# A change to a kernel

A Trainium2 kernel in raw Bass. Each change is traced through the code before it is run; then its result is given, and at the end why.

## The inputs

From the reference program:

~~~python
kernel_name = 'mk_gnn_preln_d1_gnn_r8_98e71b'
_drawn_inputs = setup_inputs
def setup_inputs(seed: int=0):
    np.random.seed(seed)
    _w = jnp.asarray
    def _rec_inputs():
        import jax
        import jax.numpy as jnp
        _gk = jax.random.key(seed)
        x = -0.0005121 + 1.001 * jax.random.normal(jax.random.fold_in(_gk, 1), (12500, 64), jnp.float32)
        _s = jax.random.randint(jax.random.fold_in(_gk, 2), (100000,), 0, 12500, jnp.int32)
        _d = jax.random.randint(jax.random.fold_in(_gk, 3), (100000,), 0, 12500, jnp.int32)
        _loop = jnp.arange(12500, dtype=jnp.int32)
        src = jnp.concatenate([_s, _d, _loop])
        dst = jnp.concatenate([_d, _s, _loop])
        _o = jnp.argsort(dst, stable=True)
        src = src[_o]
        dst = dst[_o]
        edge_weight1 = jax.random.uniform(jax.random.fold_in(_gk, 12), (212500, 1), jnp.float32, 0.0, 0.999999)
        return (x, src, dst, edge_weight1)
    x, src, dst, edge_weight1 = _rec_inputs()
    def _L0_gnn_setup():
        import jax, jax.numpy as jnp
        import numpy as np
        N_NODES = 6250
        N_EDGES = 100000
        NODE_NF = 64
        HIDDEN_NF = 128
        def _linear_params(key, fan_in, fan_out):
            kw, kb = jax.random.split(key)
            bound = 1.0 / np.sqrt(fan_in)
            W = jax.random.uniform(kw, (fan_in, fan_out), minval=-bound, maxval=bound, dtype=jnp.float32)
            b = jax.random.uniform(kb, (fan_out,), minval=-bound, maxval=bound, dtype=jnp.float32)
            return (W, b)
        key = jax.random.key(seed)
        ks = jax.random.split(key, 8)
        h = jax.random.normal(ks[0], (N_NODES, NODE_NF), dtype=jnp.float32)
        row = jax.random.randint(ks[1], (N_EDGES,), 0, N_NODES)
        col = jax.random.randint(ks[2], (N_EDGES,), 0, N_NODES)
        dist = jax.random.uniform(ks[3], (N_EDGES, 1), dtype=jnp.float32)
        eW1, eb1 = _linear_params(ks[4], 2 * NODE_NF + 1, HIDDEN_NF)
        eW2, eb2 = _linear_params(ks[5], HIDDEN_NF, HIDDEN_NF)
        nW1, nb1 = _linear_params(ks[6], HIDDEN_NF + NODE_NF, HIDDEN_NF)
        nW2, nb2 = _linear_params(ks[7], HIDDEN_NF, NODE_NF)
        return {'h': h, 'row': row, 'col': col, 'dist': dist, 'eW1': eW1, 'eb1': eb1, 'eW2': eW2, 'eb2': eb2, 'nW1': nW1, 'nb1': nb1, 'nW2': nW2, 'nb2': nb2}
    _L0_gnn_all = _L0_gnn_setup()
    _L0_gnn_in = {k: v for k, v in _L0_gnn_all.items() if k in ('eW1', 'eb1', 'eW2', 'eb2', 'nW1', 'nb1', 'nW2', 'nb2')}
    del _L0_gnn_all
    return {'x': x, 'src': src, 'dst': dst, 'edge_weight1': edge_weight1, 'L0_gnn_eW1': _L0_gnn_in['eW1'], 'L0_gnn_eb1': _L0_gnn_in['eb1'], 'L0_gnn_eW2': _L0_gnn_in['eW2'], 'L0_gnn_eb2': _L0_gnn_in['eb2'], 'L0_gnn_nW1': _L0_gnn_in['nW1'], 'L0_gnn_nb1': _L0_gnn_in['nb1'], 'L0_gnn_nW2': _L0_gnn_in['nW2'], 'L0_gnn_nb2': _L0_gnn_in['nb2']}
def setup_inputs(seed=0):
    import zlib
    import numpy as np
    out = dict(_drawn_inputs(seed))
    spreads = {}
    factors = {'edge_weight1': 43.543, 'L0_gnn_eb1': 2.706, 'L0_gnn_nb1': 4.602}
    for name, (base, spread) in spreads.items():
        noise = np.random.default_rng([zlib.crc32(name.encode()), seed]).standard_normal(out[name].shape)
        drawn = base * np.exp(spread * noise) if base else spread * noise
        out[name] = jnp.asarray(drawn.astype(out[name].dtype))
    for name, factor in factors.items():
        out[name] = (out[name] * factor).astype(out[name].dtype)
    return out
~~~

## The kernel

This version passes the check below. Parts that the changes do not touch are left out, as marked.

~~~python
import concourse.bass as bass
from concourse import mybir
from contextlib import ExitStack
N, NF, HF = 12500, 64, 128
E = 212500
P = 128
NB = (N + P - 1) // P
NPAD = NB * P
LAST = N - (NB - 1) * P
NBIN = NB + 1
C = 1664
LASTC = E - (P - 1) * C
GC = 4
SC = 32
NS = C // SC
LR = 2
R = 1 << LR
CHB = (SC * P + NBIN * (R - 1)) // (R * P) + 1
# ... lines 19 to 26 stand in the diff
BIGR = 8192
OFFC = BIGR >> (7 + LR) << LR
HC = SC // 2
def ge(eng, sem, val):
    if not isinstance(val, int) or val > 0:
        eng.wait_ge(sem, val)
def gnn(nc, x, src, dst, ew, eW1, eb1, eW2, eb2, nW1, nb1, nW2, nb2, out):
    fp32, bf16, i32 = mybir.dt.float32, mybir.dt.bfloat16, mybir.dt.int32
    ALU, ACT, AX = mybir.AluOpType, mybir.ActivationFunctionType, mybir.AxisListType
    ds = bass.ds
    rec_d = nc.dram_tensor("rec_d", (TRASH + NS * CH, R * 4), i32).ap()
    rows_d = rec_d[0:TRASH, :].rearrange("c (r w) -> (c r) w", w=4)
    q_d = nc.dram_tensor("q_d", (NPAD, HF), fp32).ap()
    hT_d = nc.dram_tensor("hT_d", (NF, NPAD), fp32).ap()
    with ExitStack() as ctx:
        def sb(name, shape, dt):
            return ctx.enter_context(nc.sbuf_tensor(name, shape, dt))
# ... lines 44 to 46 left out
        iob = sb("iob", [P, P], bf16)
        pidx = sb("pidx", [P, 1], fp32)
        identf = sb("identf", [P, P], fp32)
        identb = sb("identb", [P, P], bf16)
# ... lines 51 to 57 left out
        hpi = sb("hpi", [P, 2], i32)
        W1ab = sb("W1ab", [NF, 2, HF], fp32)
        c_bc = sb("c_bc", [P, HF], fp32)
        b2_bc = sb("b2_bc", [P, HF], fp32)
        b2s = sb("b2s", [P, 3, HF], bf16)
        b2r = sb("b2r", [P, HF], fp32)
        msk = sb("msk", [P, 3], fp32)
        B2 = sb("B2", [P, U, HF], bf16)
        W2 = sb("W2", [HF, HF], fp32)
        eb1c = sb("eb1c", [HF, 1], fp32)
        nb1c = sb("nb1c", [HF, 1], fp32)
        nW1a = sb("nW1a", [NF, HF], fp32)
        nW1b = sb("nW1b", [HF, HF], fp32)
        nW2s = sb("nW2s", [HF, NF], fp32)
        nb2_bc = sb("nb2_bc", [P, NF], fp32)
        P3all = sb("P3", [P, 3 * NPAD], bf16)
        P3 = [P3all[:, q * NPAD:(q + 1) * NPAD] for q in range(3)]
        XA = P3all[:, 0:2 * NB * NF].bitcast(fp32).rearrange("p (b f) -> p b f", f=NF)
        HA = P3all[0:NF, 2 * NB * NF:2 * NB * NF + 2 * NPAD].bitcast(fp32)
        BIG = sb("BIG", [P, NPAD], fp32)
        AGG = BIG
# ... lines 79 to 81 left out
        SRC = part(2 * C, C).bitcast(i32)
        DST = part(3 * C, C).bitcast(i32)
        AO = [part(2 * C + k * GC * P, GC * P).rearrange("p (c a) -> p c a", a=P) for k in range(4)]
# ... lines 85 to 90 left out
        T32 = part(o1, C).bitcast(i32)
        AB = [part(o1 + k * GC * P, GC * P).rearrange("p (c a) -> p c a", a=P) for k in range(2)]
        o1 += 2 * GC * P
        OREC = o1
        REC = [part(o1 + k * CW * 4, CW * 4).bitcast(i32) for k in range(4)]
        o1 += 16 * CW
        HOT = SC * NBIN
        OHA = part(NPAD - HOT, HOT).bitcast(bf16)
        assert max(o1, 4 * C + 16 * CW + C) <= NPAD - HOT
        OHS = sb("OHS", [P, 2 * HOT], bf16)
        OH = [t.rearrange("p (r u b) -> p r u b", r=4, b=NBIN) for t in (OHA, OHS[:, :])]
# ... lines 102 to 114 left out
        BT = sb("BT", [1, NT], i32)
        BK = sb("BK", [P, C], bf16)
        GA = sb("GA", [P, 4 * U * HF], fp32)
        used = [0]
        def ga(shape, dt):
            o, used[0] = used[0], used[0] + shape[1]
            assert used[0] <= 4 * U * HF
# ... lines 122 to 125 left out
        LB = [ga([P, P], fp32) for j in range(2)]
        nI = ga([P, NS], i32)
# ... lines 128 to 137 left out
        IDX = [ga([P, CHB], i32) for k in range(4)]
        cl = ga([P, 8], fp32)
        cli = ga([P, 1], i32)
# ... lines 141 to 144 left out
        PI = ga([P, 2 * SC], i32)
        i1 = ga([P, 2 * SC], i32)
        i2 = ga([P, 2 * SC], i32)
        i3 = ga([P, 2 * SC], i32)
        pki = ga([P, CW], i32)
        shi = ga([P, CW], i32)
        CB = 7
        NCH = NB // CB
        XC = [sb(f"XC{j}", [P, CB, NF], fp32) for j in range(2)]
        XM = sb("XM", [P, CB, NF], fp32)
        SQ = sb("SQ", [P, CB, NF], fp32)
        H = [sb(f"H{j}", [P, CB, NF], fp32) for j in range(2)]
        st = sb("st", [P, 4, CB], fp32)
# ... lines 158 to 171 stand in the diff
        INI = ED[:, 3072:3072 + IR * 4].bitcast(i32)
        DCI = ED[:, CH:CH + NS * CHB].rearrange("p (s m) -> p s m", m=CHB)
        IOT = ED[:, 3584:3584 + NG]
        o1 = CH + NS * CHB
        MM = ED[:, o1:o1 + CH // 2].bitcast(bf16)
# ... lines 177 to 183 stand in the diff
        s = {n: sem("s_" + n) for n in names}
        s_x = [sem(f"s_x{j}") for j in range(2)]
        s_hq = [sem(f"s_hq{j}") for j in range(2)]
        s_rec = [sem(f"s_rec{k}") for k in range(4)]
        s_g = [sem(f"s_g{k}") for k in range(4 * U)]
# ... lines 189 to 193 left out
        def blocks(g, engine):
            return nc.values_load_multi_w_load_instructions(
                BT[0:1, ds(g * U, U)], engines=[engine], min_val=0, max_val=(NB - 1) * P,
                skip_runtime_bounds_check_because="BT is clipped to them when it is made")[1]
        block = ctx.enter_context(nc.Block())
# ... lines 199 to 204 stand in the diff
        def node_steps(parts):
            at = {}
            for q in range(NCH):
                t0 = 14 + 28 * q
# ... lines 209 to 217 left out
        def stage_out(e, q):
# ... lines 219 to 221 left out
            e.dma_start(q_d[q * CB * P:(q + 1) * CB * P, :].rearrange("(b p) f -> p b f", p=P),
# ... lines 223 to 233 left out
        def _(e):
# ... lines 235 to 243 left out
            for t, a in ((W1ab[:, 0, :], eW1[0:NF, :]), (W1ab[:, 1, :], eW1[NF:2 * NF, :]),
                         (c_bc[:, :], eW1[2 * NF:2 * NF + 1, :].broadcast_to([P, HF])),
                         (b2_bc[:, :], eb2.rearrange("(a n) -> a n", a=1).broadcast_to([P, HF])),
                         (W2[:, :], eW2), (eb1c[:, :], eb1.rearrange("(n a) -> n a", a=1)),
                         (nb1c[:, :], nb1.rearrange("(n a) -> n a", a=1)),
                         (nW1a[:, :], nW1[0:NF, :]), (nW1b[:, :], nW1[NF:NF + HF, :]), (nW2s[:, :], nW2),
# ... lines 250 to 257 left out
            for q in range(NCH):
                ge(e, s["xm"], q - 1)
                if q == NCH - 1:
                    e.wait_ge(s["ms"], 4)
                load_x(XC[q % 2], q * CB, CB, s_x[q % 2])
                if q:
                    stage_out(e, q - 1)
# ... lines 265 to 285 stand in the diff
                a, b = q * QB, min(NB, (q + 1) * QB)
                e.dma_start(HA[:, a * P:b * P], hT_d[:, a * P:b * P]).then_inc(s_fx[q], 16)
                load_x(XA[:, a:b, :], a, b - a, s_fx[q])
            for q in range(NQ):
# ... lines 290 to 292 left out
        def _(e):
# ... lines 294 to 307 left out
            for t, pat, b0, cm in ((SI[:, :], [[CH, NS]], TRASH, 0), (DCI, [[CH // 2, NS], [P, CHB]], TRASH // 2, 1),
                                   (IOT, [[1, NG]], 0, 0), (IOJ, [[1, CH]], 0, 0)):
# ... lines 310 to 312 left out
            for q in range(NS):
                e.wait_ge(s["rec"], q + 1)
                for c in range(CHB):
                    e.indirect_dma_start(rec_d, bass.IndirectOffsetOnAxis(ap=IDX[q % 4][:, c:c + 1], axis=0),
                                         REC[q % 4][:, c * R * 4:(c + 1) * R * 4], None)\
                     .then_inc(s[f"scat{q % 4}"], 16)
# ... lines 319 to 340 stand in the diff
            def link(ins):
                own[0] += 1
                ins.then_inc(s_v, 1)
                e.wait_ge(s_v, own[0])
            def mark(ins):
                own[0] += 1
                ins.then_inc(s_v, 1)
                return own[0]
            e.wait_ge(s["io"], 5)
            link(e.tensor_copy(iob[:, :], iof[:, :]))
            e.tensor_scalar(identf[:, :], iof[:, :], pidx[:, :], None, ALU.is_equal)
            e.tensor_scalar(identb[:, :], iof[:, :], pidx[:, :], None, ALU.is_equal)
            e.tensor_scalar(LmM[:, :], iof[:, :], pidx[:, :], None, ALU.is_gt)
            e.tensor_scalar(Um[:, :], iof[:, :], pidx[:, :], None, ALU.is_le)
            link(e.tensor_scalar(NMI[:, :], iof[:, :], pidx[:, :], -float(BIGR), ALU.is_equal, ALU.mult))
            e.tensor_tensor(LmM[:, :], LmM[:, :], NMI[:, :], ALU.subtract).then_inc(s["cm"], 1)
            e.tensor_scalar(Lf[:, :], iof[:, :], pidx[:, :], None, ALU.is_gt)
            link(e.tensor_scalar(cl[:, 0:1], pidx[:, :], 1.0, None, ALU.add))
            e.tensor_scalar(cl[:, 1:2], pidx[:, :], float(NB), None, ALU.is_lt)
            e.tensor_scalar(cl[:, 2:3], pidx[:, :], float(NB), None, ALU.is_equal)
            link(e.tensor_scalar(DM[:, :], iof[:, :], cl[:, 0:1], None, ALU.is_equal))
            link(e.tensor_tensor(DM[:, :], identf[:, :], DM[:, :], ALU.subtract))
# ... lines 363 to 367 left out
            link(e.tensor_scalar(MK, iof4, hp[0:32, 0:1], None, ALU.is_equal))
            iof8 = iof[0:32, 0:8].rearrange("p (j l) -> p j l", l=1).broadcast_to([32, 8, 16])
            link(e.tensor_scalar(HMK, iof8, hp[0:32, 1:2], None, ALU.is_equal))
# ... lines 371 to 377 left out
            def counts(r):
                e.wait_ge(s["f1"], 2 * r + 2)
                link(e.tensor_tensor(M1, banks[r % 2][0:32, 0:256].rearrange("p (s j l) -> p s j l", j=4, l=16),
                                     MK.rearrange("p (s j) l -> p s j l", s=1).broadcast_to([32, 4, 4, 16]), ALU.mult))
                link(e.tensor_reduce(RR, M1.rearrange("p s j l -> p s l j"), axis=AX.X, op=ALU.add))
                ge(e, s["hc"], 4 * (r - 1))
                e.tensor_tensor(HM[r % 2].rearrange("p (s h l) -> p s h l", s=4, h=8),
                                HMK.rearrange("p (s h) l -> p s h l", s=1).broadcast_to([32, 4, 8, 16]),
                                RR.rearrange("p s (h l) -> p s h l", h=1).broadcast_to([32, 4, 8, 16]), ALU.mult)\
                 .then_inc(s["rr"], 1)
            for g in range(C // CG):
                j = g % 2
                ge(e, s["f1"], g - 1)
                for o, v, w in ((OA[j], HI, 8), (OB[j], LO, 16)):
                    ins = e.tensor_tensor(
                        o, iob[:, 0:w].rearrange("p (a w) -> p a w", a=1).broadcast_to([P, CG, w]),
                        v[:, g * CG:(g + 1) * CG].rearrange("p (c w) -> p c w", w=1).broadcast_to([P, CG, w]),
                        ALU.is_equal)
                ins.then_inc(s["o1"], 1)
# ... lines 397 to 402 left out
            link(e.tensor_scalar(nI[:, :], banks[2][:, 0:NS], float(R - 1), None, ALU.add))
# ... lines 404 to 441 left out
            def onehot(b):
# ... lines 443 to 445 left out
                e.tensor_tensor(OH[i % 2][:, r, u:u + 8, :], iota_b, bk, ALU.is_equal).then_inc(s["o2"], 1)
# ... lines 447 to 452 left out
            def places(i):
# ... lines 454 to 461 left out
                e.tensor_tensor(BF[k][:, :], i2[:, :], i3[:, :], ALU.add).then_inc(s["ps"], 1)
# ... lines 463 to 468 left out
            def colval(m):
# ... lines 470 to 473 left out
                e.tensor_tensor(BV[m % 2], OHB[m % 2].rearrange("p c (v b) -> p c v b", v=1).broadcast_to([P, 8, 2, CW]),
                                VAL[:, c:c + 8, :].rearrange("p c (v b) -> p c v b", b=1).broadcast_to([P, 8, 2, CW]),
                                ALU.mult).then_inc(s["bv"], 1)
# ... lines 477 to 482 left out
            def records(q):
# ... lines 484 to 500 left out
                e.scalar_tensor_tensor(out=IDX[k][:, :], in0=dsum[:, :], scalar=0.5, in1=DCI[:, q, :],
                                       op0=ALU.mult, op1=ALU.add).then_inc(s["dr"], 1)
                e.wait_ge(s_v, m2)
                e.tensor_scalar(rec[:, :, 0:1].bitcast(fp32), shi[:, :].rearrange("p (b w) -> p b w", w=1), -1.0,
                                None, ALU.add).then_inc(s["rec"], 1)
# ... lines 506 to 517 left out
            def norm1(q, _):
# ... lines 519 to 523 left out
                link(e.tensor_tensor(XM[:, :, :], X[:, :, :], bc(st[:, 1, :]), ALU.subtract))
# ... lines 525 to 527 left out
                link(e.tensor_tensor(SQ[:, :, :], XM[:, :, :], XM[:, :, :], ALU.mult))
                link(e.tensor_reduce(st[:, 2, :], SQ[:, :, :], axis=AX.X, op=ALU.add))
                e.tensor_scalar(st[:, 2, :], st[:, 2, :], 1.0 / NF, EPS, ALU.mult, ALU.add).then_inc(s["var"], 1)
            def norm2(q, _):
                e.wait_ge(s["rt"], q + 1)
                link(e.reciprocal(st[:, 3, :], st[:, 3, :]))
                link(e.tensor_tensor(XM[:, :, :], XM[:, :, :], bc(st[:, 3, :]), ALU.mult))
                ge(e, s["t1"], q - 1)
                e.tensor_scalar(H[q % 2][:, :, :], XM[:, :, :], 0.0, None, ALU.max).then_inc(s["h"], 1)
            def rest1(q, b):
                B = q * CB + b
                e.wait_ge(s["qc"], B + 1)
                o = HF * B
                e.tensor_tensor(RS[B % 2][:, :], banks[5][:, 0:HF], P3[0][:, o:o + HF],
                                ALU.subtract).then_inc(s["r1"], 1)
            def rest2(q, b):
                B = q * CB + b
                o = HF * B
                e.wait_ge(s["p2c"], B + 1)
                e.tensor_tensor(P3[2][:, o:o + HF], RS[B % 2][:, :],
                                P3[1][:, o:o + HF], ALU.subtract).then_inc(s["p3"], 1)
# ... lines 549 to 553 left out
            link(e.tensor_tensor(T32, T32, DST, ALU.add))
            link(e.tensor_scalar(VAL[:, :, 0:1], T32.rearrange("p (c w) -> p c w", w=1), 16384.0, None, ALU.add))
# ... lines 556 to 578 left out
            for q in range(3):
                e.tensor_scalar(msk[:, q:q + 1], pidx[:, :], float(q), None, ALU.is_equal)
# ... lines 581 to 584 left out
            for q in range(3):
                link(e.tensor_scalar(b2s[:, q, :], b2s[:, q, :], msk[:, q:q + 1], None, ALU.mult))
            link(e.tensor_tensor(b2s[:, 0, :], b2s[:, 0, :], b2s[:, 1, :], ALU.add))
            link(e.tensor_tensor(b2s[:, 0, :], b2s[:, 0, :], b2s[:, 2, :], ALU.add))
            link(e.tensor_copy(B2[:, :, :], b2s[:, 0:1, :].broadcast_to([P, U, HF])))
            link(e.memset(AGG[:, 0:OREC], 0.0))
# ... lines 591 to 636 stand in the diff
                for lo, hi, rows in ((a, min(b, NB - 1), P), (NB - 1, b, LAST)):
                    if lo < hi:
                        nbb = nb2_bc[0:rows, :].rearrange("p (a f) -> p a f", a=1).broadcast_to([rows, hi - lo, NF])
                        e.tensor_tensor(XA[0:rows, lo:hi, :], XA[0:rows, lo:hi, :], nbb, ALU.add).then_inc(s["fb"], 1)
            for q in range(NQ):
                bias(q)
            for q, nb in enumerate(nchunk):
# ... lines 644 to 646 left out
                z = banks[4 + q % 3][:, 0:nb * NF].rearrange("p (b f) -> p b f", f=NF)
                full_b = nb - (a + nb == NB)
                if full_b:
                    ins = e.tensor_tensor(XA[:, a:a + full_b, :], z[:, 0:full_b, :], XA[:, a:a + full_b, :], ALU.add)
                if full_b < nb:
                    ins = e.tensor_tensor(XA[0:LAST, NB - 1, :], z[0:LAST, full_b, :], XA[0:LAST, NB - 1, :], ALU.add)
                ins.then_inc(s["fo"], 1)
        @block.tensor
        def _(e):
            e.wait_ge(s["io"], 5)
            e.wait_ge(s["cm"], 1)
            def total(r):
                e.wait_ge(s["rr"], r + 1)
                for k in range(4):
                    e.matmul(banks[2][:, 4 * r + k:4 * r + k + 1], HM[r % 2][:, k * P:(k + 1) * P], onesf[0:32, 0:1],
                             start=True, stop=True).then_inc(s["hc"], 1)
            for q in range(NS):
                g, h = q // 2, q % 2
                e.wait_ge(s["o1"], g + 1)
                if q % 4 == 0:
                    ge(e, s["rr"], q // 4 - 1)
                for m in range(8):
                    c = SC * h + m * 4
                    last = e.matmul(banks[q // 4 % 2][0:32, q % 4 * 64:q % 4 * 64 + 64],
# ... lines 671 to 673 left out
                if h:
                    last.then_inc(s["f1"], 1)
# ... lines 676 to 679 left out
            e.matmul(banks[3][:, 0:NS], Lf[:, :], ccT[:, :], start=True, stop=True).then_inc(s["lb"], 1)
            e.wait_ge(s["tl"], 1)
            e.matmul(banks[4][:, 0:1], Lf[:, :], cl[:, 4:5], start=True, stop=True).then_inc(s["tb"], 1)
            e.wait_ge(s["df"], 1)
            e.matmul(banks[3][:, 0:NS], DM[:, :], dl[:, :], start=True, stop=True).then_inc(s["df"], 1)
            def ladder(t):
                i, u = t // NU, t % NU
                z = banks[i % 2][:, 0:4 * NBIN].rearrange("p (r b) -> p r b", b=NBIN)
                oh = OH[i % 2]
                e.wait_ge(s["o2"], 8 * i + (6 if u < 8 else 8))
                ge(e, s["tt"], t)
                if u == 0:
                    e.wait_ge(s["lbb"], 2 * i + 2)
                    for j in range(2):
                        last = e.matmul(z[:, 2 * j:2 * j + 2, :], LB[j][:, :],
                                        identf[:, 0:NBIN].rearrange("p (a b) -> p a b", a=1).broadcast_to([P, 2, NBIN]),
                                        start=(j == 0), stop=False, skip_group_check=True)
                    last.then_inc(s["bi"], 1)
                    for c in range(HC):
                        e.matmul(z.rearrange("p (s j) b -> p s j b", j=2)[:, :, 1, :], ones[:, :],
                                 oh.rearrange("p (s j) u b -> p s j u b", j=2)[:, :, 0, c, :],
                                 start=False, stop=False, skip_group_check=True)
                else:
                    e.matmul(z, NMI[:, :], oh[:, :, u - 1, :], start=False, stop=False, skip_group_check=True)
                    e.matmul(z, Um[:, :], oh[:, :, u - 1, :], start=False, stop=False, skip_group_check=True)
                e.matmul(z, LmM[:, :], oh[:, :, u, :], start=False, stop=(u == NU - 1), skip_group_check=True)\
                 .then_inc(s["p2"], 1)
            def place(v):
                q = v // 8
                if v % 8 == 0:
                    ge(e, s["up"], q - 1)
# ... lines 711 to 713 left out
                for k in range(GC):
                    last = e.matmul(banks[2 + q % 2][:, 0:2 * CW], AO[v % 4][:, k, :],
                                    BV[v // 2 % 2][:, v % 2 * GC + k, :, :].rearrange("p v b -> p (v b)"),
                                    start=(v % 8 == 0 and k == 0), stop=(v % 8 == 7 and k == GC - 1))
                last.then_inc(s["so"], 1)
            def chunks(q):
                e.wait_ge(s["mm"], 2 * q + 2)
                ge(e, s["dr"], q)
                for m in range(CHB):
                    last = e.matmul(banks[4][:, 3 * m:3 * m + 3], MM[0:NBIN, m * P:(m + 1) * P], dd3[0:NBIN, q, :],
                                    start=True, stop=True)
                last.then_inc(s["dd"], 1)
            def flip(q, hb):
                if hb == 0:
                    e.wait_ge(s["w"], 16 * 11)
                    e.wait_ge(s["h"], q + 1)
                    ge(e, s["r1"], CB * q)
                    ge(e, s["qc"], CB * q)
                else:
                    e.wait_ge(s["ht"], 2 * q + 1)
                for b in range(4 * hb, min(CB, 4 * hb + 4)):
                    last = e.matmul(banks[5][0:NF, (b - 4 * hb) * P:(b - 4 * hb + 1) * P],
                                    H[q % 2][:, b, :], identf[:, :], start=True, stop=True)
                last.then_inc(s["t1"] if hb else s["hd"], 1)
            def pq(q, b):
                B = q * CB + b
                e.wait_ge(s["ht"], 2 * (q + 1))
                ge(e, s["r1"], B)
                ge(e, s["qc"], B)
                e.matmul(banks[5][:, 0:2 * HF], HT[q % 2][:, b * P:(b + 1) * P],
                         W1ab[:, :, :].rearrange("p a b -> p (a b)"), start=True, stop=True).then_inc(s["pq"], 1)
            node = node_steps(((0, 6, lambda q, _: flip(q, 0)), (0, 8, lambda q, _: flip(q, 1)), (0, None, pq)))
            for t in range(NR + OFF + 3):
# ... lines 747 to 753 left out
                if 2 <= t < 14 and (t - 2) % 3 == 0:
                    k = (t - 2) // 3
                    e.wait_ge(s["m"], k + 1)
                    e.matmul(banks[4][0:1, 0:NG], ones[0:NB, 0:1],
                             MT[0:NB, 0:NG],
# ... lines 759 to 824 stand in the diff
            def inner(q):
                nb = nchunk[q]
                a = 4 * q
                for r0 in range(a // QB, (a + nb - 1) // QB + 1):
                    e.wait_ge(s_fx[r0], 32 + 16 * (r0 == NQ - 1))
                ge(e, s["fd"], q - 3)
                z = banks[q % 4][:, 0:nb * P]
                warm()
                e.matmul(z, nW1b[:, :], AGG[:, q * 512:q * 512 + nb * P], start=True, stop=False)
                warm()
                e.matmul(z, nW1a[:, :], HA[:, q * 512:q * 512 + nb * P], start=False, stop=True).then_inc(s["fz"], 1)
            def outer(r):
                e.wait_ge(s["fd"], r + 1)
                ge(e, s["fo"], r - 2)
                warm()
                warm()
                for b in range(nchunk[r]):
                    last = e.matmul(banks[4 + r % 3][:, b * NF:(b + 1) * NF], F1[r % 4][:, b * P:(b + 1) * P],
                                    nW2s[:, :], start=True, stop=True)
                last.then_inc(s["fu"], 1)
# ... lines 845 to 851 left out
        def _(e):
# ... lines 853 to 857 left out
            def base(i):
                e.wait_ge(s["dq"], 1)
                for j in range(2):
                    ge(e, s["bi"], i)
                    e.activation(LB[j][:, :], onesf[:, :], ACT.Copy, scale=lbR[:, 2 * i + j:2 * i + j + 1])\
                     .then_inc(s["lbb"], 1)
            def away(v):
                e.wait_ge(s["ps"], v // NU + 1)
                ge(e, s["a1"], v - 1)
                o = v % NU * GC
                for k in range(v % 2 == 0, GC):
                    ins = e.activation(AB[v % 2][:, k, :], iof[:, :], ACT.Abs,
                                       bias=AFn[v // NU % 2][:, o + k:o + k + 1])
                ins.then_inc(s["ab"], 1)
            def rowhot(v):
                e.wait_ge(s["ab"], v + 1)
                ge(e, s["so"], v - 3)
                k = int(v % 2 == 0)
                e.activation(AO[v % 4][:, k:GC, :], AB[v % 2][:, k:GC, :], ACT.Relu, scale=-1.0, bias=onesf[:, 0:1])\
                 .then_inc(s["a1"], 1)
            def chunksign(q, h):
                if h == 0:
                    ge(e, s["dd"], q)
                c = slice(h * (CHB // 2) * P, (CHB // 2) * P if h == 0 else CH)
                e.activation(MM[0:NBIN, c], IOJ[0:NBIN, c], ACT.Sign, bias=lbn[0:NBIN, q:q + 1]).then_inc(s["mm"], 1)
            def root(q, _):
                e.wait_ge(s["var"], q + 1)
                e.activation(st[:, 3, :], st[:, 2, :], ACT.Sqrt).then_inc(s["rt"], 1)
            def tohT(q, hb):
# ... lines 887 to 892 left out
                e.activation(HT[q % 2][:, hb * 512:hb * 512 + n], banks[5][0:NF, 0:n], ACT.Copy).then_inc(s["ht"], 1)
            def split1(q, b):
                B = q * CB + b
                o = HF * B
                e.wait_ge(s["pq"], B + 1)
                z = banks[5]
                e.activation(P3[0][:, o:o + HF], z[:, 0:HF], ACT.Copy)
                e.activation(QS[q % 2][:, b, :], z[:, HF:2 * HF], ACT.Copy).then_inc(s["qc"], 1)
            def split2(q, b):
                B = q * CB + b
                o = HF * B
                e.wait_ge(s["r1"], B + 1)
                e.activation(P3[1][:, o:o + HF], RS[B % 2][:, :], ACT.Copy).then_inc(s["p2c"], 1)
# ... lines 906 to 908 left out
            e.activation(VAL[:, :, 1:2], TWv.rearrange("p (c w) -> p c w", w=1), ACT.Copy).then_inc(s["vw"], 1)
            base(0)
            for t in range(NR + OFF + 3):
# ... lines 912 to 915 left out
                    away(v)
                if 0 <= v - 1 < NR:
                    rowhot(v - 1)
                if 0 <= v < NR and v % 8 in (1, 2):
# ... lines 920 to 956 stand in the diff
                e.activation(F1[q % 4][:, 0:nb * P], banks[q % 4][:, 0:nb * P], ACT.Silu, bias=nb1c[:, :])\
                 .then_inc(s["fd"], 1)
_INS = ["x", "src", "dst", "edge_weight1", "L0_gnn_eW1", "L0_gnn_eb1", "L0_gnn_eW2", "L0_gnn_eb2",
        "L0_gnn_nW1", "L0_gnn_nb1", "L0_gnn_nW2", "L0_gnn_nb2"]
# ... lines 961 to 974 left out
~~~

## The check

Each version is built for the chip and then run in the instruction-level simulator with its race detector on. The run must end, and the outputs must be finite and agree with the reference within bounds. A version can fail by a data race, a semaphore race, a deadlock, NaN or inf, wrong values, a read of memory that it has not written, or a refusal by the build. The simulator fills memory that was never written with NaN and refuses most reads of bytes that still belong to an earlier tile.

## Change 1, to the kernel above

~~~diff
--- before.py
+++ after.py
@@ -19,8 +19,11 @@
 CH = CHB * P
 CW = CHB * R
 U = 4
-NG = 469
-NT = NG * U
+S = 2 * U
+NSS = 235
+NT = NSS * S
+NG = NT // 4
+LOOP = (NSS - 2) // 4
 TRASH = NT * P // R
 CPT = P // R
 EPS = 1e-5
@@ -158,14 +161,14 @@
         HT = [sb(f"HT{j}", [NF, CB * P], fp32) for j in range(2)]
         QS = [sb(f"QS{j}", [P, CB, HF], fp32) for j in range(2)]
         RS = [sb(f"RS{j}", [P, HF], fp32) for j in range(2)]
-        RB = [sb(f"RB{k}", [P, U, 4], i32) for k in range(4)]
+        RB = [sb(f"RB{k}", [P, S, 4], i32) for k in range(4)]
         G = [GA[:, k * HF:(k + 1) * HF] for k in range(4 * U)]
-        OHb = [OHS[:, k * 512:(k + 1) * 512].rearrange("p (u a) -> p u a", a=P) for k in range(4)]
-        OHT = [OHS[:, 2048 + k * 512:2048 + (k + 1) * 512] for k in range(2)]
-        ED = sb("ED", [P, 8 * 512], fp32)
-        OHf = [ED[:, k * 512:(k + 1) * 512].rearrange("p (u a) -> p u a", a=P) for k in range(4)]
-        E1 = [ED[:, (4 + k) * 512:(5 + k) * 512] for k in range(2)]
-        E2 = [ED[:, (6 + k) * 512:(7 + k) * 512] for k in range(2)]
+        OHb = [OHS[:, k * S * P:(k + 1) * S * P].rearrange("p (u a) -> p u a", a=P) for k in range(4)]
+        OHT = [OHS[:, (4 + k) * S * P:(5 + k) * S * P] for k in range(2)]
+        ED = sb("ED", [P, 4 * S * P], fp32)
+        OHf = [ED[:, k * S * P:(k + 1) * S * P].rearrange("p (u a) -> p u a", a=P) for k in range(2)]
+        E1 = [ED[:, (4 + h) * 512:(5 + h) * 512] for h in range(2)]
+        E2 = [ED[:, (6 + h) * 512:(7 + h) * 512] for h in range(2)]
         F1 = E1 + E2
         IOJ = ED[:, 0:CH]
         IR = (NT + 15) // 16
@@ -177,7 +180,7 @@
         MT = ED[:, o1 + CH // 2:o1 + CH // 2 + 256].bitcast(bf16)
         assert o1 + CH // 2 + 256 <= 3072
         banks = [ctx.enter_context(nc.psum_tensor(f"bk{i}", [P, 512], fp32)) for i in range(8)]
-        TPb = [banks[k][:, :].bitcast(bf16)[:, 0:512] for k in range(2)]
+        TPb = [banks[k][:, :].bitcast(bf16) for k in range(2)]
         names = ("rr hc fb cst io w ms ed edc o1 f1 cc lb tl tb df dq m mb o2 p2 tt lbb bi cm vw ps bv a0 ab a1 so mm dd dr up rec "
                  "xm sq h t1 ht pq p1 r1 p2c p3 qc fin htd qd ini scat0 scat1 scat2 scat3 "
                  "gt oh st ad tp z1 z2 ap oT of e1 e2 zero var rt hd fz fu fo fd outs one").split()
@@ -199,6 +202,8 @@
         NU = 2 * SC // GC
         NR = NS // 2 * NU
         OFF = NU + 2
+        def there(i, k):
+            return not isinstance(i, int) or 0 <= 4 * i + k < NSS
         def batch(b):
             return b // 8, b % 2 * 2 + b % 8 // 4, b % 4 // 2 * 8
         LEAD = 14
@@ -265,21 +270,21 @@
             stage_out(e, NCH - 1)
             for k in range(4):
                 e.wait_ge(s[f"scat{k}"], 16 * CHB * (NS // 4))
-            rg = rows_d.rearrange("(g u p) w -> p g u w", p=P, u=U)
-            def load_rec(i, k):
-                g = i * 4 + k
-                ge(e, s["st"], g - 3)
-                ge(e, s["oh"], g - 3)
-                e.dma_start(RB[k][:, :, :], rg[:, ds(g, 1), :, :].rearrange("p a u w -> p (a u) w"))\
+            rg = rows_d.rearrange("(g u p) w -> p g u w", p=P, u=S)
+            def load_rec(b, k):
+                t = b + k
+                ge(e, s["st"], 2 * t - 6)
+                ge(e, s["oh"], 2 * t - 6)
+                e.dma_start(RB[k][:, :, :], rg[:, ds(t, 1), :, :].rearrange("p a u w -> p (a u) w"))\
                  .then_inc(s_rec[k], 16)
             for k in range(4):
                 load_rec(0, k)
-            with e.Fori(1, NG // 4) as i:
+            with e.Fori(1, NSS // 4) as i:
                 for k in range(4):
-                    load_rec(i, k)
-            for k in range(NG % 4):
-                load_rec(NG // 4, k)
-            e.wait_ge(s["z1"], NG)
+                    load_rec(i * 4, k)
+            for k in range(NSS % 4):
+                load_rec(NSS // 4 * 4, k)
+            e.wait_ge(s["z1"], 2 * NSS)
             for j in range(2):
                 e.wait_ge(s_hq[j], 32 * (NCH // 2))
             for q in range(NQ):
@@ -319,22 +324,22 @@
             e.wait_ge(s_hq[0], 32 * (NCH // 2))
             e.wait_ge(s_hq[1], 32 * (NCH // 2))
             def gather(i, k):
-                g = i * 4 + k
-                for u in range(U):
-                    if u == 0:
-                        ge(e, s["z1"], g - 3)
-                        e.wait_ge(s_rec[k], i * 16 + 16)
+                t = i * 4 + k
+                e.wait_ge(s_rec[k], i * 16 + 16)
+                for u in range(S):
+                    if u % U == 0:
+                        ge(e, s["z1"], 2 * t + (u // U - 3))
                         e.sem_inc(s["gt"], 1)
-                    e.indirect_dma_start(G[k * U + u], None, q_d,
+                    e.indirect_dma_start(G[k % 2 * S + u], None, q_d,
                                          bass.IndirectOffsetOnAxis(ap=RB[k][:, u, 1:2], axis=0))\
-                     .then_inc(s_g[k * U + u], 16)
+                     .then_inc(s_g[k % 2 * S + u], 16)
             for k in range(4):
                 gather(0, k)
-            with e.Fori(1, NG // 4) as i:
+            with e.Fori(1, NSS // 4) as i:
                 for k in range(4):
                     gather(i, k)
-            for k in range(NG % 4):
-                gather(NG // 4, k)
+            for k in range(NSS % 4):
+                gather(NSS // 4, k)
         @block.vector
         def _(e):
             own = [0]
@@ -591,46 +596,53 @@
             for k in range(4):
                 e.wait_ge(s[f"scat{k}"], 16 * CHB * (NS // 4))
             e.memset(AGG[:, OREC:NPAD], 0.0).then_inc(s["ad"], 1)
-            def build(g, k, n):
-                e.wait_ge(s_rec[k], n * 16 + 16)
-                ge(e, s["tp"], g - 3)
-                ge(e, s["of"], g - 3)
-                for u in range(U):
-                    ins = e.tensor_scalar(OHb[k][:, u, :], iob[:, :], RB[k][:, u, 0:1].bitcast(fp32),
-                                          None, ALU.is_equal)
-                ins.then_inc(s["oh"], 1)
-            def weigh(i, k):
-                for u in range(U):
-                    e.wait_ge(s_g[k * U + u], i * 16 + 16)
-                    ins = e.scalar_tensor_tensor(out=G[k * U + u], in0=c_bc[:, :],
-                                                 scalar=RB[k][:, u, 2:3].bitcast(fp32),
-                                                 in1=G[k * U + u], op0=ALU.mult, op1=ALU.add)
-                ins.then_inc(s["st"], 1)
-            def add(g, k):
-                e.wait_ge(s["ap"], g + 1)
-                vs = blocks(g, mybir.EngineType.DVE)
-                for u, v in enumerate(vs):
-                    e.wait_ge(s["ad"], g * U + (u + 1))
-                    e.tensor_tensor(AGG[:, ds(v, P)], banks[6 + k % 2][:, u * P:(u + 1) * P],
-                                    AGG[:, ds(v, P)], ALU.add).then_inc(s["ad"], 1)
-            build(0, 0, 0)
-            for k in range(4):
-                build(k + 1, (k + 1) % 4, (k + 1) // 4)
-                weigh(0, k)
-                if k >= 2:
-                    add(k - 2, k - 2)
-            with e.Fori(1, NG // 4 - 1) as i:
+            def build(i, k, u):
+                t = i * 4 + k
+                if u == 0:
+                    e.wait_ge(s_rec[k % 4], (i + k // 4) * 16 + 16)
+                if u % U == 0:
+                    ge(e, s["tp"], t - 3)
+                    ge(e, s["of"], 2 * t + (u // U - 7))
+                ins = e.tensor_scalar(OHb[k % 4][:, u, :], iob[:, :], RB[k % 4][:, u, 0:1].bitcast(fp32),
+                                      None, ALU.is_equal)
+                if u % U == U - 1:
+                    ins.then_inc(s["oh"], 1)
+            def weigh(i, k, us):
+                for u in us:
+                    j = k % 2 * S + u
+                    e.wait_ge(s_g[j], (i * 2 + k // 2) * 16 + 16)
+                    ins = e.scalar_tensor_tensor(out=G[j], in0=c_bc[:, :],
+                                                 scalar=RB[k % 4][:, u, 2:3].bitcast(fp32),
+                                                 in1=G[j], op0=ALU.mult, op1=ALU.add)
+                    if u % U == U - 1:
+                        ins.then_inc(s["st"], 1)
+            def add(i, k, u, vs):
+                t = i * 4 + k
+                if u % U == 0:
+                    e.wait_ge(s["ap"], 2 * t + (u // U + 1))
+                    vs[:] = blocks(t * 2 + u // U, mybir.EngineType.DVE)
+                v = vs[u % U]
+                e.wait_ge(s["ad"], t * S + (u + 1))
+                e.tensor_tensor(AGG[:, ds(v, P)], banks[6 + u // U][:, u % U * P:(u % U + 1) * P],
+                                AGG[:, ds(v, P)], ALU.add).then_inc(s["ad"], 1)
+            def step(i, k):
+                vs = []
+                for u in range(S):
+                    if there(i, k - 3):
+                        add(i, k - 3, u, vs)
+                    if there(i, k + 2):
+                        build(i, k + 2, u)
+                if there(i, k):
+                    weigh(i, k, (6, 7))
+                if there(i, k + 1):
+                    weigh(i, k + 1, range(6))
+            for k in (-2, -1, 0, 1, 2, 3):
+                step(0, k)
+            with e.Fori(1, LOOP) as i:
                 for k in range(4):
-                    build(i * 4 + (k + 1), (k + 1) % 4, i + (k + 1) // 4)
-                    weigh(i, k)
-                    add(i * 4 + (k - 2), k % 4)
-            for g in range(4 * (NG // 4 - 1), NG):
-                if g + 1 < NG:
-                    build(g + 1, (g + 1) % 4, (g + 1) // 4)
-                weigh(g // 4, g % 4)
-                add(g - 2, (g - 2) % 4)
-            for g in (NG - 2, NG - 1):
-                add(g, g % 4)
+                    step(i, k)
+            for k in range(NSS + 3 - 4 * LOOP):
+                step(LOOP, k)
             def bias(q):
                 a, b = q * QB, min(NB, (q + 1) * QB)
                 e.wait_ge(s_fx[q], 32 + 16 * (b == NB))
@@ -759,66 +771,67 @@
                              start=True, stop=True).then_inc(s["mb"], 1)
                 for f, q, b in node.get(t, ()):
                     f(q, b)
-            def mA(g, k):
-                e.wait_ge(s["oh"], g + 1)
-                ge(e, s["oT"], g - 1)
-                tp = TPb[k % 2]
-                for u in range(U):
-                    last = e.transpose(tp[:, u * P:(u + 1) * P], OHb[k][:, u, :], identb[:, :])
+            def mA(i, k):
+                t = i * 4 + k
+                for h in range(2):
+                    e.wait_ge(s["oh"], 2 * t + (h + 1))
+                    ge(e, s["oT"], 2 * t + (h - 3))
+                    for u in range(h * U, h * U + U):
+                        last = e.transpose(TPb[k % 2][:, u * P:(u + 1) * P], OHb[k % 4][:, u, :], identb[:, :])
                 last.then_inc(s["tp"], 1)
-            def mB(g, k):
-                vs = blocks(g, mybir.EngineType.PE)
-                e.wait_ge(s["oT"], g + 1)
-                e.wait_ge(s["st"], g + 1)
-                ge(e, s["e1"], g - 1)
+            def mB(i, k, h):
+                t = i * 4 + k
+                vs = blocks(t * 2 + h, mybir.EngineType.PE)
+                e.wait_ge(s["oT"], 2 * t + (h + 1))
+                e.wait_ge(s["st"], 2 * t + (h + 1))
+                ge(e, s["e1"], 2 * t + (h - 1))
                 for u, v in enumerate(vs):
-                    z = banks[2 + k % 2][:, u * P:(u + 1) * P]
-                    e.matmul(z, G[k * U + u], identf[:, :], start=True, stop=False)
+                    z = banks[2 + h][:, u * P:(u + 1) * P]
+                    w = h * U + u
+                    e.matmul(z, G[k % 2 * S + w], identf[:, :], start=True, stop=False)
                     for q in range(3):
-                        last = e.matmul(z, P3[q][:, ds(v, HF)], OHT[k % 2][:, u * P:(u + 1) * P],
+                        last = e.matmul(z, P3[q][:, ds(v, HF)], OHT[k % 2][:, w * P:(w + 1) * P],
                                         start=False, stop=(q == 2))
                 last.then_inc(s["z1"], 1)
-            def mC(g, k):
-                e.wait_ge(s["e1"], g + 1)
-                ge(e, s["e2"], g - 1)
-                z = banks[4 + k % 2]
+            def mC(i, k, h):
+                t = i * 4 + k
+                e.wait_ge(s["e1"], 2 * t + (h + 1))
+                ge(e, s["e2"], 2 * t + (h - 1))
+                z = banks[4 + h]
                 e.matmul(z[:, :], ones[:, :], B2[:, :, :].rearrange("p a b -> p (a b)"), start=True, stop=False)
                 for u in range(U):
-                    last = e.matmul(z[:, u * HF:(u + 1) * HF], E1[k % 2][:, u * P:(u + 1) * P], W2[:, :],
+                    last = e.matmul(z[:, u * HF:(u + 1) * HF], E1[h][:, u * P:(u + 1) * P], W2[:, :],
                                     start=False, stop=(u == U - 1))
                 last.then_inc(s["z2"], 1)
-            def mD(g, k):
-                e.wait_ge(s["e2"], g + 1)
-                e.wait_ge(s["of"], g + 1)
-                ge(e, s["ad"], (g - 1) * U + 1)
+            def mD(i, k, h):
+                t = i * 4 + k
+                e.wait_ge(s["e2"], 2 * t + (h + 1))
+                e.wait_ge(s["of"], 2 * t + (h + 1))
+                ge(e, s["ad"], t * S + (h * U + U + 1 - S))
                 for u in range(U):
-                    last = e.matmul(banks[6 + k % 2][:, u * P:(u + 1) * P], E2[k % 2][:, u * HF:(u + 1) * HF],
-                                    OHf[k][:, u, :], start=True, stop=True)
+                    last = e.matmul(banks[6 + h][:, u * P:(u + 1) * P], E2[h][:, u * HF:(u + 1) * HF],
+                                    OHf[k % 2][:, h * U + u, :], start=True, stop=True)
                 last.then_inc(s["ap"], 1)
+            def step(i, k):
+                if there(i, k + 1):
+                    mA(i, k + 1)
+                for h in range(2):
+                    if there(i, k - 1):
+                        mC(i, k - 1, h)
+                    if there(i, k - 2):
+                        mD(i, k - 2, h)
+                if there(i, k):
+                    for h in range(2):
+                        mB(i, k, h)
             e.wait_ge(s["p3"], NB)
             e.wait_ge(s["qc"], NB)
-            for k in range(4):
-                mA(k, k)
-                if k >= 2:
-                    mD(k - 2, k - 2)
-                if k >= 1:
-                    mC(k - 1, k - 1)
-                mB(k, k)
-            with e.Fori(1, NG // 4) as i:
+            for k in (-1, 0, 1, 2, 3):
+                step(0, k)
+            with e.Fori(1, LOOP) as i:
                 for k in range(4):
-                    g = i * 4 + k
-                    mA(g, k)
-                    mD(i * 4 + (k - 2), (k - 2) % 4)
-                    mC(i * 4 + (k - 1), (k - 1) % 4)
-                    mB(g, k)
-            for g in range(4 * (NG // 4), NG):
-                mA(g, g % 4)
-                mD(g - 2, (g - 2) % 4)
-                mC(g - 1, (g - 1) % 4)
-                mB(g, g % 4)
-            mD(NG - 2, (NG - 2) % 4)
-            mC(NG - 1, (NG - 1) % 4)
-            mD(NG - 1, (NG - 1) % 4)
+                    step(i, k)
+            for k in range(NSS + 2 - 4 * LOOP):
+                step(LOOP, k)
             e.wait_ge(s["ad"], NT + 1)
             def warm():
                 e.matmul(banks[7][:, :], ones[:, :], B2[:, :, :].rearrange("p a b -> p (a b)"), start=True, stop=True)
@@ -920,37 +933,46 @@
                     chunksign(v // 8, v % 8 - 1)
                 for f, q, b in node.get(t, ()):
                     f(q, b)
-            def tcopy(g, k):
-                e.wait_ge(s["tp"], g + 1)
-                ge(e, s["z1"], g - 1)
-                e.activation(OHT[k % 2], TPb[k % 2], ACT.Copy).then_inc(s["oT"], 1)
-                ge(e, s["ap"], g - 3)
-                e.activation(OHf[k], OHb[k], ACT.Copy).then_inc(s["of"], 1)
-            def silu1(g, k):
-                e.wait_ge(s["z1"], g + 1)
-                ge(e, s["z2"], g - 1)
-                e.activation(E1[k % 2], banks[2 + k % 2][:, :], ACT.Silu, bias=eb1c[:, :]).then_inc(s["e1"], 1)
-            def silu2(g, k):
-                e.wait_ge(s["z2"], g + 1)
-                ge(e, s["ap"], g - 1)
-                e.activation(E2[k % 2], banks[4 + k % 2][:, :], ACT.Silu).then_inc(s["e2"], 1)
+            def tcopy(i, k, h):
+                t = i * 4 + k
+                c = slice(h * 512, h * 512 + 512)
+                e.wait_ge(s["tp"], t + 1)
+                ge(e, s["z1"], 2 * t + (h - 3))
+                e.activation(OHT[k % 2][:, c], TPb[k % 2][:, c], ACT.Copy).then_inc(s["oT"], 1)
+            def fcopy(i, k, h):
+                t = i * 4 + k
+                c = slice(h * U, h * U + U)
+                e.wait_ge(s["oh"], 2 * t + (h + 1))
+                ge(e, s["ap"], 2 * t + (h - 3))
+                e.activation(OHf[k % 2][:, c, :], OHb[k % 4][:, c, :], ACT.Copy).then_inc(s["of"], 1)
+            def silu1(i, k, h):
+                t = i * 4 + k
+                e.wait_ge(s["z1"], 2 * t + (h + 1))
+                ge(e, s["z2"], 2 * t + (h - 1))
+                e.activation(E1[h], banks[2 + h][:, :], ACT.Silu, bias=eb1c[:, :]).then_inc(s["e1"], 1)
+            def silu2(i, k, h):
+                t = i * 4 + k
+                e.wait_ge(s["z2"], 2 * t + (h + 1))
+                ge(e, s["ap"], 2 * t + (h - 1))
+                e.activation(E2[h], banks[4 + h][:, :], ACT.Silu).then_inc(s["e2"], 1)
+            def step(i, k):
+                for h in range(2):
+                    if there(i, k - 2):
+                        silu2(i, k - 2, h)
+                    if there(i, k - 1):
+                        silu1(i, k - 1, h)
+                for f, o in ((tcopy, 0), (fcopy, -1)):
+                    if there(i, k + o):
+                        for h in range(2):
+                            f(i, k + o, h)
             e.wait_ge(s["w"], 16 * 11)
             for k in range(4):
-                tcopy(k, k)
-                if k:
-                    silu2(k - 1, k - 1)
-                silu1(k, k)
-            with e.Fori(1, NG // 4) as i:
+                step(0, k)
+            with e.Fori(1, LOOP) as i:
                 for k in range(4):
-                    g = i * 4 + k
-                    tcopy(g, k)
-                    silu2(i * 4 + (k - 1), (k - 1) % 4)
-                    silu1(g, k)
-            for g in range(4 * (NG // 4), NG):
-                tcopy(g, g % 4)
-                silu2(g - 1, (g - 1) % 4)
-                silu1(g, g % 4)
-            silu2(NG - 1, (NG - 1) % 4)
+                    step(i, k)
+            for k in range(NSS + 2 - 4 * LOOP):
+                step(LOOP, k)
             for q, nb in enumerate(nchunk):
                 e.wait_ge(s["fz"], q + 1)
                 ge(e, s["fu"], q - 3)
~~~

### Trace

1. Hunks in order.
- Constants: `S` = 8, `NSS` = 235, `NT` = 1880 (was 1876), `NG` = 470 (was 469), `LOOP` = 58. `TRASH` = 60160.
- Buffers: `RB` widened; `OHb`, `OHT`, `OHf`, `E1`, `E2` recut in `OHS` and `ED`; `TPb` now a whole bank.
- `there` added.
- Sync queue: `load_rec` per 8 tiles; its `z1` wait becomes 470.
- GpSimd: `gather` with slot `k % 2 * S + u`.
- Vector: `build`, `weigh`, `add`, `step`.
- Tensor: `mA` to `mD`, `step`; banks 0 to 7.
- Scalar: `tcopy`, `fcopy`, `silu1`, `silu2`, `step`.

2. Sizes. NB = 98 and NBIN = 99, so HOT = 3168 and `OHS` holds 6336 bf16. `OHb` takes 4096 and `OHT` ends at 6144. `ED` stays 4096 wide: `OHf` 0 to 2047, `E1` to 3071, `E2` to 4095. `IOT` ends at 3584 + 470 = 4054. `IR` is still 118, so `INI` ends at 3544. `MT` holds 512 bf16 against 470, and `banks[4][0:1, 0:NG]` fits 512 fp32. `TPb` is 1024 bf16 = 2 KiB, one bank. All slices fit.

3. Space. `RB` grows 4 × 64 = 256 bytes, `BT` by 16, for 272 bytes. The printed large buffers (`P3` 75264, `BIG` 50176, `OHS` 12672, `GA` 8192, `ED` 16384, `XC`/`XM`/`SQ`/`H` 10752, `HT`+`QS` 14336, `RS` 1024, `RB` 512, `BT` 7520, `BK` 3328) give 200160 bytes, and the printed constants add nearly 8 KB. Against about 208 KiB usable, hidden declarations decide the remainder, so the total cannot be formed. Growth is small; a small risk stays.

4. Loop coverage. Vector runs t = -2..3, then i = 1..57 (t = 4..231), then six steps 232..237. `build(t+2)` covers 0..234 because `there(58, k+2)` stops at k = 0. `add(t-3)` ends at 234. `weigh` gets u = 0..5 one step early and u = 6, 7 in its own step. Tensor runs -1..236: `mA(t+1)`, `mC(t-1)`, `mD(t-2)` all end at 234. Scalar runs 0..236 and `fcopy(t-1)`, `silu2(t-2)` end at 234. In the symbolic loops every index is in range: at i = 57, k = 3, t + 2 = 233.

5. Record loads. Tile t+4 reuses `RB[k]` after `st` ≥ 2t+2 and `oh` ≥ 2t+2. `st` rises at u = 3 and u = 7 in the order (t,3), (t,7), (t+1,3), so 2t+2 means all weighing of t is done. `weigh` waited on `s_g`, so the gather's read of its offsets has ended and its `s_rec` wait has passed. No two loads share a counter in flight. The last trips use t = 232, 233, 234.

6. Gather. Slots for t were last used by t-2. Half h waits `z1` ≥ 2t+h-3, exactly the count after `mB(t-2, h)`. For t = 1 both values are ≤ 0; t = 2 waits for 1 and 2. `s_g` targets: t = 3 gives (0·2 + 1)·16 + 16 = 32, the second DMA on slots 8..15. For `weigh(i, 4, ...)` the slot base is 0 and the count (2i+2)·16 + 16, matching t//2 = 2i+2. One DMA per counter is in flight, as the Trainium skill's page on DMA asks.

7. Is `OHb` or `OHT` overwritten early? `build(t)` waits `tp` ≥ t-3, so `mA(t-4)` is done, and `of` ≥ 2t+h-7, so `fcopy(t-4, h)` is done. `tcopy(t, h)` waits `z1` ≥ 2t+h-3, so `mB(t-2, h)` is done. `fcopy(t, h)` waits `ap` ≥ 2t+h-3, so `mD(t-2, h)` is done with `OHf[k % 2]`. Each is exact.

8. Does a transpose write a bank while `tcopy` still reads its other half? `mA(t)` half 0 waits only `oT` ≥ 2t-3, which is `tcopy(t-2, 0)`; `tcopy(t-2, 1)` reads columns 512..1023 of the same bank. The Trainium skill's PSUM page says engines must be kept apart by bank and quadrant, not address, so this would be a collision. The Tensor queue order decides: `mA(t)` is in step t-1, and step t-2 ended with `mB(t-2, 1)`, which waits `oT` ≥ 2(t-2)+2. That counts `tcopy(t-2, 1)`. For t = 2, `mB(0, 1)` waited for 2. In the other direction `tp` rises once, after both halves. No overlap is possible.

9. Other banks. Bank 2+h: `mB(t, h)` waits `e1` ≥ 2t+h-1, the read of t-1. Bank 4+h: `mC` waits the same count of `e2`. Bank 6+h: `mD(t, h)` waits `ad` ≥ 8t+4h-3; the initial 1 plus 8(t-1)+4h+4 adds is the same number. `add` waits `ap` ≥ 2t+h+1. `E1[h]` is rewritten after `z2` ≥ 2t+h-1 and `E2[h]` after `ap` ≥ 2t+h-1, both matching the last reader.

10. Deadlock? Scalar step t needs `mB(t-1)`, `mC(t-2)`, `mD(t-3)` and `mA(t)`, all of Tensor step t-1 or earlier. Tensor step t needs Scalar step t, plus `add(t-3)` and `weigh(t, 6..7)` of Vector step t. Vector step t needs `mD(t-3)` (Tensor t-1), `fcopy(t-2)` (Scalar t-1), and for `weigh(t+1, 0..5)` the gather behind `mB(t-1, 1)`, also Tensor t-1. Each edge points backwards or along one direction within a step. Start: Vector -2 and -1 build tiles 0 and 1; Tensor -1 runs `mA(0)`; Scalar 0 runs `tcopy(0)`; Vector 0 weighs u = 6, 7; `mB(0)` runs. Progress holds.

11. Accumulation order on Vector: `add` waits `ad` ≥ 8t+u+1, its predecessor's own increment, with `build` interleaved on other memory. `vs[:] = blocks(...)` refills at u = 0 and 4, and `t * 2 + u // U` indexes `BT` at 8t+4h, matching the record rearrangement with u = 8. Register use of the doubled loads is decided outside the printed lines.

12. Phase edges. `ED` is first written by `silu1(0)` and `fcopy(0)` after `z1` ≥ 1, past the Tensor queue's reads of `MM`. `OHS` beyond 3072 is first written after all `scat` waits or later, past the ladder. The P3 reload waits `z1` ≥ 470. The tail waits `ad` ≥ 1881 = 8·235+1 before `warm` writes bank 7. The hidden initialisation of 1880 tiles is not printed; 16·118 = 1888 covers it.

13. The riskiest new access is the half-bank transpose against `tcopy`; `e.wait_ge(s["oT"], 2 * t + (h + 1))` in `mB` closes it. What remains is unseen space and register use. The forecast is a pass.

Verdict before the run: it passes the check (chance of passing: 83 in 100).

### Result

The version passed the check.

## Why change 1 passed

A near version failed with a data race:

~~~text
PsumBankConflict: PSUM bank conflict (core 0): PE WRITE(bk0) and the earlier Activation READ(bk0) both use PSUM bank 0, partitions 0-31, and nothing orders them: the earlier instruction is Activation instruction #2369 and engine PE is only synchronized with Activation instructions through #2368.
Prior Instruction I-22895 : ACT Activation wait:S[s_tp]>=1 out=[dt.bfloat16@OHS_set+4096:[[6336, 128], [1, 512]]] in=[dt.bfloat16@bk0_set:[[1024, 128], [1, 512]], 0, 1, 0] func=ActivationFunctionType.Copy  update:S[s_oT]++1
[cut]
~~~

From that version to this one:

~~~diff
--- before.py
+++ after.py
@@ -602,5 +602,5 @@
                     e.wait_ge(s_rec[k % 4], (i + k // 4) * 16 + 16)
                 if u % U == 0:
-                    ge(e, s["tp"], 2 * t + (u // U - 7))
+                    ge(e, s["tp"], t - 3)
                     ge(e, s["of"], 2 * t + (u // U - 7))
                 ins = e.tensor_scalar(OHb[k % 4][:, u, :], iob[:, :], RB[k % 4][:, u, 0:1].bitcast(fp32),
@@ -779,5 +779,5 @@
                     for u in range(h * U, h * U + U):
                         last = e.transpose(TPb[k % 2][:, u * P:(u + 1) * P], OHb[k % 4][:, u, :], identb[:, :])
-                    last.then_inc(s["tp"], 1)
+                last.then_inc(s["tp"], 1)
             def mB(i, k, h):
                 t = i * 4 + k
@@ -937,5 +937,5 @@
                 t = i * 4 + k
                 c = slice(h * 512, h * 512 + 512)
-                e.wait_ge(s["tp"], 2 * t + (h + 1))
+                e.wait_ge(s["tp"], t + 1)
                 ge(e, s["z1"], 2 * t + (h - 3))
                 e.activation(OHT[k % 2][:, c], TPb[k % 2][:, c], ACT.Copy).then_inc(s["oT"], 1)
~~~

The easiest place to break is one bank shared by two halves. `TPb[k % 2]` is now a whole 2 KiB bank: `mA` writes columns 0 to 511 and 512 to 1023, and `tcopy` reads it in two halves.

The rule is in the Trainium skill's PSUM page and in the message: two engines must be kept apart by bank and quadrant, so disjoint columns give no protection.

Two orders are needed. From write to read, `last.then_inc(s["tp"], 1)` stands after both halves in `mA`, and `e.wait_ge(s["tp"], t + 1)` holds both halves of `tcopy`. From read to the next write, `mA(t)` itself waits only for 2t - 3 and 2t - 2 on `oT`. But `mB(t-2, 1)`, ahead of it on the same Tensor queue, has already waited for 2t - 2, which counts both copies of tile t - 2.

The near version raised `tp` once per half and waited for `2 * t + (h + 1)`. Its message shows the Activation read with `wait:S[s_tp]>=1`, bank `bk0`, columns 0 to 511, output at `OHS_set+4096`. That is `tcopy` half 0 of an even tile, likely tile 0. The PE write is likely the half 1 transposes of the same tile: by then the queue had no wait that covered this read, hence "only synchronized with Activation instructions through #2368".

The trace in hindsight. The forecast was right. Step 8 decided it: it asks about different columns of one bank, closes the reuse direction by the `oT` wait in `mB`, and closes the direction that failed in the near version with "`tp` rises once, after both halves". Step 13 names the reuse direction as the riskiest, while the run shown broke the other one. Steps 3 and 11 left the full SBUF total and the register use to unprinted lines; the build and run settle both for this version. Step 12 rested on an unprinted initialisation of the extra records, and the pass settles that for the simulator. Chip behaviour: not run.

To carry over. When a PSUM tile grows to fill one bank and its producer and consumer are split into halves, check both directions by bank: either the consumer's first half waits until the producer has written the last half, or the producer's last half waits for the consumer's read of the first half; and the next write must follow the last read.
